# A change to a kernel

A Trainium2 kernel in Tile. Each change is traced through the code before it is run; then its result is given, and at the end why.

## The inputs

From the reference program:

~~~python
kernel_name = 'mk_decoder_preln_d4_seqx_r8_7ec63b'
~~~

The reference program's inputs, by name, type and shape:

~~~text
x: float32 [1, 1024, 128]
ctx_1024: float32 [1, 6404, 128]
mask_BxS2_bf1: bool [1, 6404]
mask_Bx1x1xS2_ik0: int32 [1, 1, 1, 6404]
L0_attn_W_Q: float32 [128, 128]
L0_attn_W_K: float32 [128, 128]
L0_attn_W_V: float32 [128, 128]
L0_attn_W_O: float32 [128, 128]
L0_xattn_Wq: float32 [128, 1024]
L0_xattn_bq: float32 [1024]
L0_xattn_Wk: float32 [128, 1024]
L0_xattn_bk: float32 [1024]
L0_xattn_Wv: float32 [128, 1024]
L0_xattn_bv: float32 [1024]
L0_xattn_Wo: float32 [1024, 128]
L0_xattn_bo: float32 [128]
L0_ffn_w1_w: float32 [512, 128]
L0_ffn_w1_s: float32 [512]
L0_ffn_w2_w: float32 [512, 128]
L0_ffn_w2_s: float32 [512]
L0_ffn_h1_w: float32 [512, 512]
L0_ffn_h1_s: float32 [512]
L0_ffn_h2_w: float32 [512, 512]
L0_ffn_h2_s: float32 [512]
L0_ffn_w3_w: float32 [128, 512]
L0_ffn_w3_s: float32 [128]
L1_attn_Wq: float32 [128, 1024]
L1_attn_bq: float32 [1024]
L1_attn_Wk: float32 [128, 1024]
L1_attn_bk: float32 [1024]
L1_attn_Wv: float32 [128, 1024]
L1_attn_bv: float32 [1024]
L1_attn_Wo: float32 [1024, 128]
L1_attn_bo: float32 [128]
L1_xattn_Wq: float32 [128, 128]
L1_xattn_Wkv: float32 [128, 256]
L1_ffn_W1: float32 [512, 128]
L1_ffn_b1: float32 [512]
L1_ffn_W2: float32 [128, 512]
L1_ffn_b2: float32 [128]
L2_attn_W_in: float32 [192, 128]
L2_attn_W_gate: float32 [192, 128]
L2_attn_conv_w: float32 [192, 1, 4]
L2_attn_conv_b: float32 [192]
L2_attn_W_out: float32 [128, 192]
L2_attn_rg_in_w: float32 [192, 192]
L2_attn_rg_in_b: float32 [192]
L2_attn_rg_gate_w: float32 [192, 192]
L2_attn_rg_gate_b: float32 [192]
L2_attn_forget_lambda: float32 [192]
L2_attn_mlp_gate_w: float32 [192, 128]
L2_attn_mlp_up_w: float32 [192, 128]
L2_attn_mlp_down_w: float32 [128, 192]
L2_attn_norm1_w: float32 [128]
L2_attn_norm2_w: float32 [128]
L2_xattn_Wq: float32 [128, 128]
L2_xattn_Wk: float32 [128, 128]
L2_xattn_Wv: float32 [128, 128]
L2_xattn_Wo: float32 [128, 128]
L2_ffn_sim_matrix: float32 [128, 16]
L2_ffn_gates: float32 [16]
L2_ffn_q_proj: float32 [16, 128, 128]
L2_ffn_k_proj: float32 [16, 128, 128]
L2_ffn_v_proj: float32 [16, 128, 128]
L2_ffn_o_proj: float32 [16, 128, 128]
L3_attn_W_Q: float32 [8, 16, 16]
L3_attn_W_K: float32 [8, 16, 16]
L3_attn_W_V: float32 [8, 16, 16]
L3_attn_W_G: float32 [128, 128]
L3_attn_W_O: float32 [128, 128]
L3_attn_gn_weight: float32 [128]
L3_attn_gn_bias: float32 [128]
L3_xattn_Wq: float32 [128, 128]
L3_xattn_bq: float32 [128]
L3_xattn_Wk: float32 [128, 128]
L3_xattn_bk: float32 [128]
L3_xattn_Wv: float32 [128, 128]
L3_xattn_bv: float32 [128]
L3_xattn_Wo: float32 [128, 128]
L3_xattn_bo: float32 [128]
L3_ffn_gate: float32 [128, 8]
L3_ffn_experts_w1: float32 [8, 128, 512]
L3_ffn_experts_w2: float32 [8, 512, 128]
L3_ffn_experts_w3: float32 [8, 128, 512]
~~~

## The kernel

This version passes the check below. Parts that the changes do not touch are left out, as marked.

~~~python
import math
from contextlib import ExitStack
import numpy as np
import concourse.bass as bass
import concourse.tile as tile
from concourse import mybir
from concourse.masks import make_identity, make_causal_mask
F32 = mybir.dt.float32
BF16 = mybir.dt.bfloat16
I32 = mybir.dt.int32
U8 = mybir.dt.uint8
AF = mybir.ActivationFunctionType
ALU = mybir.AluOpType
AX = mybir.AxisListType
PSUM = bass.MemoryType.PSUM
P = 128
S = 1024
NT = S // P
D = 128
NK = 6404
NKT = (NK + P - 1) // P
BANK = 512
# ... lines 23 to 42 left out
def _pack(*parts):
    out = np.zeros((P, sum(a.shape[1] for a in parts)), np.float32)
    at = 0
    for a in parts:
        out[:a.shape[0], at:at + a.shape[1]] = a
        at += a.shape[1]
    return out
def _constants():
    c = {}
    f = np.float32
    cols = np.zeros((P, 4), f)
    p = np.arange(P)
# ... lines 55 to 58 left out
    c["c_first"] = (p % 8 == 0).astype(f)[None, :]
    c["c_iota"] = np.arange(16, dtype=f)
    inv = (f(10000.0) ** (f(-2.0) * np.arange(4, dtype=f) / f(8))).astype(f)
    ang = (np.arange(S, dtype=f)[:, None] * inv).astype(f).astype(np.float64)
    cos, sin = np.repeat(np.cos(ang), 2, 1).T, np.repeat(np.sin(ang), 2, 1).T
    sin = sin * np.where(np.arange(8) % 2 == 0, -1.0, 1.0)[:, None]
    c["c_rope"] = np.tile(np.concatenate([cos, sin], 1), (4, 1)).astype(f)
    scale = (np.arange(0, 16, 2, dtype=f) + f(0.4 * 16)) / f(1.4 * 16)
    pos = np.arange(S, dtype=f)
    scl = (scale[None, :].astype(np.float64) ** (pos / f(512.0))[:, None]).astype(f)
    inv = (f(1.0) / f(10000.0) ** (np.arange(8, dtype=f) / f(8))).astype(f)
    ang = (pos[:, None] * inv[None, :]).astype(f).astype(np.float64)
    sign = np.where(np.arange(16) % 2 == 0, -1.0, 1.0)[:, None]
    t = np.zeros((32, 4, S), f)
    for i, k in ((0, scl), (2, (f(1.0) / scl).astype(f))):
        t[:16, i] = np.repeat(np.cos(ang) * k, 2, 1).T
        t[:16, i + 1] = np.repeat(np.sin(ang) * k, 2, 1).T * sign
    c["c_xpos"] = t.reshape(32, -1)
    gam = (1.0 - np.exp(np.linspace(math.log(1.0 / 32.0), math.log(1.0 / 512.0), 8))).astype(f)
    diff = np.arange(S)[None, :] - np.arange(P)[:, None]
# ... lines 79 to 86 stand in the diff
    g = _constants()
    g["x"] = a["x"].reshape(S, D)
    g["ctxT"] = a["ctx_1024"].reshape(NK, D).T
    for name, src in (("mask0", "mask_BxS2_bf1"), ("mask3", "mask_Bx1x1xS2_ik0")):
        m = np.zeros(NKT * P, a[src].dtype)
        m[:NK] = a[src].reshape(NK)
        g[name] = m.view(np.int32).reshape(NKT, -1)
    wq, wk = a["L0_attn_W_Q"].T, a["L0_attn_W_K"].T
    g["A1"] = _pack(wq, _swap(wq), wk, _swap(wk), a["L0_attn_W_V"].T, a["L0_attn_W_O"].T)
# ... lines 96 to 101 left out
    g["F1"] = _pack(a[n + "w1_w"].T, a[n + "w2_w"].T, _chunks(a[n + "w3_w"].T),
                    *(_col(a[n + k + "_s"]) for k in ("w1", "w2", "h1", "h2")))
    g["F2"] = _chunks(a[n + "h1_w"].T)
    g["F3"] = _chunks(a[n + "h2_w"].T)
# ... lines 106 to 110 left out
    g["C_bv"], g["C_bo"] = a[n + "bv"], a[n + "bo"]
    g["D1"] = _pack(a["L1_xattn_Wq"], a["L1_xattn_Wkv"])
    n = "L1_ffn_"
    g["G1"] = _pack(a[n + "W1"].T, _chunks(a[n + "W2"].T), _col(a[n + "b1"]))
    g["G_b2"] = a[n + "b2"]
    n = "L2_attn_"
    g["H1"] = _pack(
        a[n + "W_in"].T, a[n + "W_gate"].T, a[n + "mlp_gate_w"].T, a[n + "mlp_up_w"].T,
        _chunks(a[n + "W_out"].T, 96), _chunks(a[n + "mlp_down_w"].T, 96),
        _chunks(a[n + "rg_in_w"].T, 96), _chunks(a[n + "rg_gate_w"].T, 96),
        _col(a[n + "norm1_w"]), _col(a[n + "norm2_w"]), _chunks(a[n + "conv_w"].reshape(192, 4), 96),
# ... lines 122 to 155 left out
class Decoder:
    def __init__(self, ctx, tc, I):
        self.tc, self.nc, self.I = tc, tc.nc, I
# ... lines 159 to 161 left out
        self.sm = ctx.enter_context(tc.tile_pool(name="sm", bufs=2))
# ... lines 163 to 166 left out
        self.ident = b.tile([P, P], F32, name="ident")
        make_identity(nc, self.ident)
        self.ones = b.tile([P, P], F32, name="ones")
# ... lines 170 to 177 left out
        self.xT = b.tile([P, S], F32, name="xT")
        self.some = b.tile([P, 2], F32, name="some")
        self.w3 = b.tile([P, 770], F32, name="w3")
        self.held = ExitStack()
        self.flip = 0
    def weights(self, *parts):
        w = self.wp.tile([P, WCOLS], F32, tag="w", name="w_" + parts[0])
        at = 0
# ... lines 186 to 196 left out
    def matmul(self, *a, **k):
        return self.tc.keep_in_program_order(self.nc.tensor.matmul(*a, **k))
    def copy(self, out, in_):
        self.flip ^= 1
        if self.flip:
            self.nc.vector.tensor_copy(out, in_)
        else:
            self.nc.scalar.copy(out, in_)
    def m(self, ps):
        return ps.tile([P, BANK], F32, tag="m", name="m")
    def transposed(self, ps, dst, src, scale=None):
# ... lines 208 to 217 left out
    def normalised(self, out, src):
        nc = self.nc
        st = self.sm.tile([P, NT, 6], F32, tag="st", name="st")
        mv = self.sm.tile([P, NT, 2], F32, tag="mv", name="mv")
# ... lines 222 to 241 left out
    def add_bias(self, b):
        self.nc.vector.tensor_tensor(self.x, self.x, b[:, None, :].to_broadcast([P, NT, D]), ALU.add)
    def add_product(self, ps, pairs):
        nc = self.nc
        for h in range(2):
# ... lines 247 to 252 left out
            xs = self.x[:, 4 * h:4 * h + 4, :].rearrange("p t d -> p (t d)")
# ... lines 254 to 261 left out
    def small_core(self, ps, pool, qT, kT, v, nk, oT, weigh):
        nc = self.nc
        vw = v.shape[3]
        for h in range(2):
            acc = ps.tile([P, BANK], F32, tag="acc", name="acc")
            nc.vector.memset(acc, 0.0)
            kts = range(4 * (h + 1))
            late = []
            def values(t, off, w, ps_):
                for j in range(4):
                    nc.tensor.matmul(acc[32 * j:32 * j + vw, off:off + w], lhsT=v[:, t, j, :], rhs=ps_[j // 2][:, j % 2, :w],
                                     start=t == kts[0], stop=t == kts[-1], tile_position=(0, 32 * j))
            for t in kts:
                q0 = max(t * P, h * BANK)
                w = (h + 1) * BANK - q0
                ss = [ps.tile([P, 2, BANK], F32, tag="s", name="s") for _ in range(2)]
# ... lines 278 to 291 left out
    def small_out(self, ps, pool, o, w):
        oT = pool.tile([P, S], F32, tag="ofT", name="ofT", bufs=1)
        self.transposed(ps, oT, o)
        self.add_product(ps, [(oT, w)])
    def small_values(self, ps, v, srcT, w, nk, hd, bias=None):
        nc = self.nc
        nkt = (nk + P - 1) // P
        per = BANK // (4 * hd)
        for t0 in range(0, nkt, per):
            m = self.m(ps)
            ts = range(t0, min(t0 + per, nkt))
# ... lines 303 to 318 left out
    def rotated(self, ps, pool, out, w, ws, cos, sin, scale=None):
# ... lines 320 to 322 left out
        for o, wt, tab in ((a, w, cos), (b, ws, sin)):
# ... lines 324 to 333 left out
        w = pool.tile([P, n, S], F32, tag="tab", name="w_tab", bufs=1)
# ... lines 335 to 337 left out
    def wide_attention(self, ps, pool, qT, kT, v, nk, take, fill=iter(())):
# ... lines 339 to 345 left out
        def maxima(h, neg):
            mx = pool.tile([P, 4, nch], F32, tag="mx", name="mx")
            for c in range(nch):
                a, b = c * BANK, min((c + 1) * BANK, nk)
                for t in range(4):
                    q0 = h * BANK + t * P
                    m = self.m(ps)
                    nc.tensor.matmul(m[:, :b - a], lhsT=qT[:, q0:q0 + P], rhs=kT[:, a:b], start=True, stop=True)
                    nc.vector.tensor_reduce(mx[:, t, c:c + 1], m[:, :b - a], AX.X, ALU.max)
                    yield
            r = pool.tile([P, 4], F32, tag="r", name="r")
            part = pool.tile([P, 4], BF16, tag="part", name="part")
            nc.vector.tensor_reduce(r, mx, AX.X, ALU.max, negate=True)
            for i in range(3):
                nc.vector.tensor_copy(part, r)
                nc.vector.tensor_copy(mpad[:, :, i], part)
                if i < 2:
                    nc.vector.tensor_tensor(r, r, part, ALU.subtract)
            m = self.m(ps)
            for t in range(4):
                nc.tensor.transpose(m[:, t * P:(t + 1) * P], mpad[:, t, :], self.ident)
            nc.vector.tensor_copy(neg, m)
        negs = [pool.tile([P, BANK], BF16, tag="neg", name="neg") for _ in range(2)]
# ... lines 369 to 371 left out
        for h in range(2):
            hs = slice(h * BANK, (h + 1) * BANK)
            beside = maxima(1, negs[1]) if h == 0 else iter(())
            acc = ps.tile([P, BANK], F32, tag="acc", name="acc")
            tot = pool.tile([P, BANK], F32, tag="tot", name="tot")
            late = []
            def values(t, n, p):
                nc.tensor.matmul(acc, lhsT=v[:n, t, :], rhs=p[:n, :], start=t == 0, stop=t == nkt - 1)
# ... lines 380 to 396 left out
            oT = pool.tile([P, BANK], F32, tag="oT", name="oT")
# ... lines 398 to 403 left out
            rd = pool.tile([P, 4], F32, tag="rd", name="rd")
# ... lines 405 to 407 left out
    def l0_attn(self):
        nc, tc = self.nc, self.tc
        w = self.weights("A1")
        wv, wo = w[:, 512:640], w[:, 640:768]
        kd = self.dram.tile([P, 8, S], BF16, name="kd0")
        qd = self.dram.tile([P, 8, S], BF16, name="qd0")
        with tc.tile_pool(name="a", bufs=2) as pool:
# ... lines 415 to 426 left out
            with tc.tile_pool(name="a0", bufs=2) as pool0, tc.tile_pool(name="a0_ps", bufs=2, space=PSUM) as ps0:
# ... lines 428 to 434 left out
                cos, sin = self.tables(pool0, "c_rope")
# ... lines 436 to 452 left out
            with tc.tile_pool(name="a1", bufs=2) as pool1, tc.tile_pool(name="a1_ps", bufs=2, space=PSUM) as ps0:
                ps = _Psum(ps0, m2=2, s=3, acc=1)
                def maxima(n):
                    if n < 8:
                        return self.pairs_max(ps, pool1, qPs[n % 4], kPs[n % 4], n // 4, mpad, S, causal)
                    return ()
# ... lines 459 to 461 left out
                for n in range(8):
                    g, h = n % 4, n // 4
                    oT = pool1.tile([P, BANK], F32, tag="oT", name="oT")
                    self.pairs_core(ps, pool1, qPs[g], kPs[g], v, g, h, oT, AF.Exp, 64, maxima(n + 1), causal=causal)
                    self.pairs_norm(ps, pool1, oT, o, g, h)
            with tc.tile_pool(name="a2", bufs=2) as pool2, tc.tile_pool(name="a2_ps", bufs=2, space=PSUM) as ps0:
                self.small_out(_Psum(ps0, m=8), pool2, o, wo)
    def key_mask(self, ps, pool, name, dt):
        nc = self.nc
        raw = pool.tile([NKT, self.I[name].shape[1]], I32, tag="raw", name="raw", bufs=1)
        nc.sync.dma_start(out=raw, in_=self.I[name])
# ... lines 473 to 475 left out
        nc.tensor.transpose(m[:, :NKT], rows, self.ident[:NKT, :NKT])
# ... lines 477 to 480 left out
    def mask_row(self, out, rows, t0=0, n=NK):
        nc, full = self.nc, n // P
        if full:
            nc.sync.dma_start(out=out[:, :full * P].rearrange("o (t p) -> o t p", p=P), in_=rows[t0:t0 + full, :])
        if n % P:
            nc.sync.dma_start(out=out[:, full * P:n], in_=rows[t0 + full:t0 + full + 1, :n % P])
    def l0_xattn(self):
        nc, tc = self.nc, self.tc
        w1, w2, w3 = self.weights("B1"), self.weights("B2", "B_bv", "B_bo"), self.weights("B3")
        wq, wk, bq, bk = w1[:, :1024], w1[:, 1024:2048], w1[:, 2048:2056], w1[:, 2056:2064]
        wv, bv, bo = w2[:, :1024], w2[:, 1024:2048], w2[:, 2048:2176]
        chunks = (NK + BANK - 1) // BANK
        with tc.tile_pool(name="b", bufs=2) as pool, tc.tile_pool(name="b_ps", bufs=2, space=PSUM) as ps0:
            ps = _Psum(ps0, m=3, s=2, acc=1)
            rows, keep = self.key_mask(ps, pool, "mask0", U8)
            drop = pool.tile([P, NKT], F32, tag="drop", name="drop", bufs=1)
            nc.vector.tensor_scalar(drop, keep, 0.0, NEG, ALU.is_equal, ALU.mult)
# ... lines 498 to 504 stand in the diff
                nc.vector.tensor_copy(bars[:, a:b], m[:, :b - a])
            three = pool.tile([P, P], BF16, tag="three", name="three", bufs=1)
            nc.gpsimd.memset(three, 0.0)
            for h in range(2):
                nc.gpsimd.memset(three[64 * h:64 * h + 3, :], 1.0)
# ... lines 510 to 512 left out
            self.add_bias(bo)
            def keys_of(p):
                hs_ = slice(p * P, (p + 1) * P)
                qT = pool.tile([P, S], F32, tag="qT", name="qT")
                kT = pool.tile([P, NK], F32, tag="kT", name="kT")
                def steps():
                    for _, hs, m in self.hidden(ps, [wq[:, hs_]], [self.xT]):
                        nc.vector.tensor_scalar(qT[:, hs], m, bq[:, p:p + 1], 0.125, ALU.add, ALU.mult)
                    for c in range(chunks):
                        a, b = c * BANK, min((c + 1) * BANK, NK)
                        m = self.m(ps)
                        nc.tensor.matmul(m[:, :b - a], lhsT=wk[:, hs_], rhs=self.ctxT[:, a:b], start=True, stop=True)
# ... lines 525 to 531 stand in the diff
                for c in range(chunks):
                    if fill:
                        next(fill, None)
                    a, b = c * BANK, min((c + 1) * BANK, NK)
                    for t in range(4):
                        q0 = hf * BANK + t * P
                        ms = [self.m(ps), self.m(ps)]
                        for j, m in enumerate(ms):
                            r = slice(64 * j, 64 * j + 64)
                            nc.tensor.matmul(m[:, :b - a], lhsT=qT[r, q0:q0 + P], rhs=kT[r, a:b], start=True, stop=True)
                        for j, m in enumerate(ms):
                            junk = pool.tile([P, BANK], F32, tag="junk", name="junk", bufs=1)
                            nc.vector.tensor_tensor_reduce(junk[:, :b - a], m[:, :b - a], bars[:, a:b], 1.0, -3.0e38,
                                                           ALU.add, ALU.max, mx[:, t, j, c:c + 1])
                        yield
# ... lines 547 to 552 stand in the diff
                    nc.vector.tensor_copy(mp[:, :, :, i], part)
                    if i < 2:
                        nc.vector.tensor_tensor(r, r, part, ALU.subtract)
                m = self.m(ps)
                for t in range(4):
                    nc.tensor.transpose(m[:, t * P:(t + 1) * P], mpad[:, t, :], self.ident)
                nc.vector.tensor_copy(neg, m)
            def fill_values(v, p, t0):
                ts = range(t0, min(t0 + 4, NKT))
                m = self.m(ps)
                for i, t in enumerate(ts):
                    n = min(P, NK - t * P)
                    nc.tensor.matmul(m[:n, i * P:(i + 1) * P], lhsT=self.ctxT[:, t * P:t * P + n],
                                     rhs=wv[:, p * P:(p + 1) * P], start=True, stop=True)
                full = sum((t + 1) * P <= NK for t in ts)
                for lo, cnt, n in ((0, full, P), (full, len(ts) - full, NK % P)):
                    if cnt:
                        nc.vector.tensor_tensor(
# ... lines 571 to 580 stand in the diff
                        for j in range(2):
                            nc.tensor.matmul(acc[64 * j:64 * j + 64, :], lhsT=v[:n, t, 64 * j:64 * j + 64], rhs=pr[:n, j, :],
                                             start=t == 0, stop=t == NKT - 1, tile_position=(0, 64 * j))
                    late.clear()
                if hf == 0:
                    fill_values(v, p, 0)
                for t0 in range(0, NKT, 2):
                    new = []
                    for t in range(t0, min(t0 + 2, NKT)):
                        n = min(P, NK - t * P)
# ... lines 591 to 605 stand in the diff
                    values()
                    for t, n, pr in ps_:
                        if t == 0:
                            nc.gpsimd.tensor_copy(tot, pr)
                        else:
                            nc.gpsimd.tensor_tensor(tot[:n], tot[:n], pr[:n], ALU.add)
                    late += ps_
                    if hf == 0 and t0 % 4 == 0 and t0 + 4 < NKT:
# ... lines 614 to 648 stand in the diff
        sc = [w1[:, 1536 + 4 * i:1540 + 4 * i] for i in range(4)]
        s3 = w1[:, 1552:1680]
        with tc.tile_pool(name="f", bufs=2) as pool, tc.tile_pool(name="f_ps", bufs=2, space=PSUM) as ps0:
            ps = _Psum(ps0, m=8)
            self.layernorm(ps)
            h1 = pool.tile([P, 4, S], F32, tag="h", name="h1")
            for c in range(4):
                cs = slice(c * P, (c + 1) * P)
                a, b = self.hidden(ps, [w1[:, cs]], [self.xT]), self.hidden(ps, [w1[:, 512:1024][:, cs]], [self.xT])
# ... lines 658 to 662 left out
            for k, w in ((2, w2), (3, w3)):
# ... lines 664 to 669 left out
            for h in range(2):
# ... lines 671 to 677 left out
                nc.vector.tensor_tensor(y, m.rearrange("p (t d) -> p t d", d=P),
                                        s3[:, None, :].to_broadcast([P, 4, P]), ALU.mult)
                xs = self.x[:, 4 * h:4 * h + 4, :]
                nc.vector.tensor_tensor(xs, xs, y, ALU.add)
    def l1_attn(self):
        nc, tc = self.nc, self.tc
# ... lines 684 to 776 stand in the diff
        with tc.tile_pool(name="d", bufs=2) as pool, tc.tile_pool(name="d_ps", bufs=2, space=PSUM) as ps0:
            ps = _Psum(ps0, m=4, s=3, acc=1)
            kT = pool.tile([P, NK], F32, tag="kT", name="kT", bufs=1)
            v = pool.tile([P, NKT, P], F32, tag="v", name="v", bufs=1)
            qT = pool.tile([P, S], F32, tag="qT", name="qT", bufs=1)
            for c in range(0, NK, BANK):
# ... lines 783 to 785 left out
                self.copy(kT[:, c:c + n], m[:, :n])
            self.layernorm(ps)
            for _, hs, m in self.hidden(ps, [w[:, :128]], [self.xT]):
                nc.vector.tensor_scalar(qT[:, hs], m, 1.0 / math.sqrt(128.0), None, ALU.mult)
            def fill():
                for t0 in range(0, NKT, 4):
                    m = self.m(ps)
                    ts = range(t0, min(t0 + 4, NKT))
                    for i, t in enumerate(ts):
# ... lines 795 to 797 left out
                    full = sum((t + 1) * P <= NK for t in ts)
                    for lo, cnt, n in ((0, full, P), (full, len(ts) - full, NK % P)):
                        if cnt:
                            nc.scalar.copy(v[:n, t0 + lo:t0 + lo + cnt, :],
                                           m[:n, lo * P:(lo + cnt) * P].rearrange("p (t r) -> p t r", r=P))
                    yield
            def take(t, o, rd):
                nc.vector.scalar_tensor_tensor(self.x[:, t, :], o, rd, self.x[:, t, :], ALU.mult, ALU.add)
            self.wide_attention(ps, pool, qT, kT, v, NK, take, fill())
    def l1_ffn(self):
        nc, tc = self.nc, self.tc
        w = self.weights("G1", "G_b2")
        with tc.tile_pool(name="g", bufs=2) as pool, tc.tile_pool(name="g_ps", bufs=2, space=PSUM) as ps0:
            ps = _Psum(ps0, m=8)
            wt = pool.tile([P, 2, 512], F32, tag="wt", name="wt", bufs=1)
            for i in range(2):
                src = w[:, 512 * i:512 * i + 512]
                tot = pool.tile([P, 1], F32, tag="tot", name="tot")
# ... lines 816 to 835 left out
    def l2_attn(self):
# ... lines 837 to 842 left out
        with tc.tile_pool(name="h", bufs=1) as pool, tc.tile_pool(name="h_ps", bufs=2, space=PSUM) as ps0:
# ... lines 844 to 848 left out
            def beside(n):
# ... lines 850 to 911 left out
            def onto(dst, src, wt):
                for h in range(2):
                    m = self.m(ps)
                    for i in range(4):
                        t = 4 * h + i
                        for c in range(2):
                            nc.tensor.matmul(m[:, i * P:(i + 1) * P], lhsT=src[:, c, t * P:(t + 1) * P],
                                             rhs=wt[:, c * P:(c + 1) * P], start=c == 0, stop=c == 1)
                    d = dst[:, 4 * h:4 * h + 4, :].rearrange("p t d -> p (t d)")
                    nc.vector.tensor_tensor(d, d, m, ALU.add)
# ... lines 922 to 945 left out
    def split_keys(self, ps, pool, w, kd, bk=None, mask=None):
# ... lines 947 to 961 left out
        for c in range((NK + BANK - 1) // BANK):
# ... lines 963 to 973 left out
            if mask is not None:
                row = pool.tile([1, BANK], F32, tag="row", name="row", bufs=1)
# ... lines 976 to 983 left out
    def all_values(self, ps, v, w, copy):
        nc = self.nc
        for t0 in range(0, NKT, 4):
            m = self.m(ps)
            ts = range(t0, min(t0 + 4, NKT))
            for i, t in enumerate(ts):
                n = min(P, NK - t * P)
                nc.tensor.matmul(m[:n, i * P:(i + 1) * P], lhsT=self.ctxT[:, t * P:t * P + n], rhs=w, start=True, stop=True)
            full = sum((t + 1) * P <= NK for t in ts)
            for lo, cnt, n in ((0, full, P), (full, len(ts) - full, NK % P)):
                if cnt:
                    copy(v[:n, t0 + lo:t0 + lo + cnt, :, 0:8],
                         m[:n, lo * P:(lo + cnt) * P].rearrange("p (t h r) -> p t h r", h=16, r=8))
            yield
    def pairs_read(self, tiles, src, g, n):
        step = 4 * BANK
        for a in range(0, n, step):
            b = min(a + step, n)
            for i, t in enumerate(tiles):
                at = 16 * (2 * g + i)
                self.nc.sync.dma_start(out=t[:, a:b], in_=src[at:at + 16, :, a:b].rearrange("p i c -> (p i) c"))
    def pairs_max(self, ps, pool, qP, kP, h, mpad, nk=NK, causal=None):
# ... lines 1006 to 1041 left out
    def pairs_core(self, ps, pool, qP, kP, v, g, h, oT, func, rows, beside=None, between=None, causal=None):
        nc = self.nc
        acc = ps.tile([P, BANK], F32, tag="acc", name="acc")
# ... lines 1045 to 1047 left out
        beside = iter(beside or ())
        late = []
        nk = NK if causal is None else (h + 1) * BANK
        nkt = (nk + P - 1) // P
        def values(t, n, off, ws):
            for j in range(4):
                matmul(acc[32 * j:32 * j + v.shape[3], off:], lhsT=v[:n, t, 4 * g + j, :], rhs=ws[j][:n, :BANK - off],
                       start=t == 0, stop=t == nkt - 1, tile_position=(0, 32 * j))
# ... lines 1056 to 1101 left out
        mv = m.rearrange("p (t j r) -> p t j r", t=4, r=32)
        rd = pool.tile([P, 4, 4], F32, tag="rd", name="rd")
# ... lines 1104 to 1106 left out
    def l2_xattn(self):
# ... lines 1108 to 1115 left out
        with tc.tile_pool(name="e", bufs=2) as pool, tc.tile_pool(name="e_ps", bufs=2, space=PSUM) as ps0:
# ... lines 1117 to 1151 left out
                    oT = pool.tile([P, BANK], F32, tag="oT", name="oT")
# ... lines 1153 to 1177 left out
                nxt = pool.tile([P, NT, e], F32, tag="nxt", name="nxt", bufs=1)
# ... lines 1179 to 1187 left out
    def l2_ffn(self):
        nc, tc = self.nc, self.tc
        wq, wk, wv = self.weights("M_q", "M_sim", "M_gates"), self.weights("M_k"), self.weights("M_v")
# ... lines 1191 to 1193 left out
        with tc.tile_pool(name="m", bufs=2) as pool:
            wgt = pool.tile([P, NT, E], F32, tag="wgt", name="wgt", bufs=1)
            qT = pool.tile([P, S], F32, tag="qT", name="qT", bufs=1)
            kT = pool.tile([P, S], F32, tag="kT", name="kT", bufs=1)
# ... lines 1198 to 1226 left out
            with tc.tile_pool(name="m_ps", bufs=2, space=PSUM) as ps0:
# ... lines 1228 to 1277 left out
            with tc.tile_pool(name="m_ps2", bufs=2, space=PSUM) as ps0:
# ... lines 1279 to 1282 left out
            with tc.tile_pool(name="m_ps3", bufs=2, space=PSUM) as ps0:
# ... lines 1284 to 1288 left out
    def l3_attn(self):
# ... lines 1290 to 1294 left out
        wv, wg, wo = w[:, 1024:1152], w[:, 1152:1280], w[:, 1280:1408]
        gw, gb = w[:, 1408:1536], w[:, 1536:1664]
        with tc.tile_pool(name="r", bufs=2) as pool, tc.tile_pool(name="r_ps", bufs=2, space=PSUM) as ps0:
# ... lines 1298 to 1308 left out
                qT = pool.tile([P, S], F32, tag="qT", name="qT")
                kT = pool.tile([P, S], F32, tag="kT", name="kT")
# ... lines 1311 to 1315 left out
                oT = pool.tile([P, S], F32, tag="oT", name="oT", bufs=1)
# ... lines 1317 to 1329 left out
            st = pool.tile([P, 64], F32, tag="st", name="st", bufs=1)
# ... lines 1331 to 1349 left out
    def l3_xattn(self):
# ... lines 1351 to 1353 left out
        bv, bo = w[:, 514:642], w[:, 642:770]
        qd = self.dram.tile([P, 8, S], BF16, name="qd3")
        with tc.tile_pool(name="x", bufs=2) as pool:
# ... lines 1357 to 1363 left out
            with tc.tile_pool(name="x0", bufs=2) as pool0, tc.tile_pool(name="x0_ps", bufs=2, space=PSUM) as ps0:
# ... lines 1365 to 1384 left out
            with tc.tile_pool(name="x1", bufs=2) as pool1, tc.tile_pool(name="x1_ps", bufs=2, space=PSUM) as ps0:
                ps = _Psum(ps0, m2=2, s=3, acc=1)
                def maxima(n):
                    if n < 8:
                        return self.pairs_max(ps, pool1, qPs[n // 2], kPs[n // 2 % 2], n % 2, mpad)
                    return ()
                for n in range(8):
                    g, h = n // 2, n % 2
                    oT = pool1.tile([P, BANK], F32, tag="oT", name="oT")
# ... lines 1394 to 1397 left out
            with tc.tile_pool(name="x2", bufs=2) as pool2, tc.tile_pool(name="x2_ps", bufs=2, space=PSUM) as ps0:
# ... lines 1399 to 1401 left out
    def l3_ffn(self):
# ... lines 1403 to 1405 left out
        with tc.tile_pool(name="y", bufs=2) as pool, tc.tile_pool(name="y_ps", bufs=2, space=PSUM) as ps0:
# ... lines 1407 to 1446 left out
class _Psum:
    def __init__(self, pool, **bufs):
        self.pool, self.bufs = pool, bufs
    def tile(self, shape, dtype, tag, name):
        return self.pool.tile(shape, dtype, tag=tag, name=name, bufs=self.bufs[tag])
LAYERS = ["l0_attn", "l0_xattn", "l0_ffn", "l1_attn", "l1_xattn", "l1_ffn",
          "l2_attn", "l2_xattn", "l2_ffn", "l3_attn", "l3_xattn", "l3_ffn"]
def build(tc, I, out, layers=LAYERS):
# ... lines 1455 to 1472 left out
    I = {k: nc.dram_tensor("in_" + k, v.shape, mybir.dt.from_np(v.dtype), kind="ExternalInput").ap()
         for k, v in arrays.items()}
# ... lines 1475 to 1479 left out
~~~

## The check

Each version is built for the chip and then run in the instruction-level simulator with its race detector on. The run must end, and the outputs must be finite and agree with the reference within bounds. A version can fail by a data race, a semaphore race, a deadlock, NaN or inf, wrong values, a read of memory that it has not written, or a refusal by the build. The simulator fills memory that was never written with NaN and refuses most reads of bytes that still belong to an earlier tile. Tile gives a tile its slot at its first write; tiles of one tag take their slots in the order in which the code first writes them, while other ready work may be reordered; a deadlock over slots is found when the kernel is built.

## Change 1, to the kernel above

~~~diff
--- before.py
+++ after.py
@@ -79,8 +79,9 @@
     dec = gam.astype(np.float64)[None, :, None] ** np.maximum(diff, 0)[:, None, :]
     c["c_decay"] = np.where(diff[:, None, :] >= 0, dec, 0.0).astype(f).reshape(P, -1)
     th = (f(math.pi / (2.0 * S)) * np.arange(S, dtype=f)).astype(np.float64)
-    dist = np.where(diff >= 0, np.cos(math.pi / (2.0 * S) * diff), 0.0)
-    c["c_cosw"] = np.concatenate([dist, np.tile(np.cos(th), (P, 1)), np.tile(np.sin(th), (P, 1))], 1).astype(f)
+    dist = np.where(diff >= 0, np.cos(math.pi / (2.0 * S) * diff), 0.0)[:, :P]
+    c["c_cosw"] = np.concatenate([dist, np.tile(np.cos(th), (P, 1)), np.tile(np.sin(th), (P, 1)),
+                                  np.cos(th).reshape(NT, P).T, np.sin(th).reshape(NT, P).T], 1).astype(f)
     return c
 def _layout(inp):
     a = {k: np.asarray(v) for k, v in inp.items()}
@@ -498,7 +499,7 @@
             bars = pool.tile([P, NK], BF16, tag="bars", name="bars", bufs=1)
             for c in range(chunks):
                 a, b = c * BANK, min((c + 1) * BANK, NK)
-                row = pool.tile([1, BANK], F32, tag="oT", name="row")
+                row = pool.tile([1, BANK], F32, tag="oT", name="row", bufs=1)
                 self.mask_row(row[:, :b - a], rows, 4 * c, b - a)
                 m = self.m(ps)
                 nc.tensor.matmul(m[:, :b - a], lhsT=self.ones[0:1, :], rhs=row[:, :b - a], start=True, stop=True)
@@ -525,7 +526,7 @@
                         nc.scalar.activation(kT[:, a:b], m[:, :b - a], AF.Identity, bias=bk[:, p:p + 1])
                         yield
                 return qT, kT, steps()
-            def maxima(qT, kT, fill, hf, neg):
+            def maxima(qT, kT, fill, hf, neg, every):
                 mx = pool.tile([P, 4, 2, 13], F32, tag="mx", name="mx")
                 if fill:
                     next(fill)
@@ -547,6 +548,13 @@
                 r = pool.tile([P, 4, 2], F32, tag="r", name="r", bufs=1)
                 part = pool.tile([P, 4, 2], BF16, tag="part", name="part", bufs=1)
                 nc.vector.tensor_reduce(r, mx, AX.X, ALU.max, negate=True)
+                for j in range(2):
+                    m = self.m(ps)
+                    for t in range(4):
+                        d = pool.tile([P, P], F32, tag="diag", name="diag")
+                        nc.vector.tensor_scalar(d, self.ident, r[:, t, j:j + 1], None, ALU.mult)
+                        nc.tensor.matmul(m[:, t * P:(t + 1) * P], lhsT=self.ones, rhs=d, start=True, stop=True)
+                    nc.scalar.copy(every[:, j, :], m)
                 mp = mpad.rearrange("p t (j r) -> p t j r", r=64)
                 for i in range(3):
                     nc.vector.tensor_copy(part, r)
@@ -571,10 +579,10 @@
                             v[:n, t0 + lo:t0 + lo + cnt, :],
                             m[:n, lo * P:(lo + cnt) * P].rearrange("p (t r) -> p t r", r=P),
                             bv[:n, None, p * P:(p + 1) * P].to_broadcast([n, cnt, P]), ALU.add)
-            def core(p, hf, qT, kT, neg, v, beside):
+            def core(p, hf, qT, kT, neg, every, v, beside, before):
                 hs = slice(hf * BANK, (hf + 1) * BANK)
                 acc = ps.tile([P, BANK], F32, tag="acc", name="acc")
-                tot = pool.tile([P, 2, BANK], F32, tag="tot", name="tot", bufs=1)
+                tot = pool.tile([P, 2, BANK], F32, tag="tot", name="tot")
                 late = []
                 def values():
                     for t, n, pr in late:
@@ -591,15 +599,18 @@
                         s = ps.tile([P, 2, BANK], F32, tag="s", name="s")
                         for j in range(2):
                             r = slice(64 * j, 64 * j + 64)
-                            nc.tensor.matmul(s[:n, j, :], lhsT=kT[r, t * P:t * P + n], rhs=qT[r, hs], start=True, stop=False)
+                            nc.tensor.matmul(s[:n, j, :], lhsT=kT[r, t * P:t * P + n], rhs=qT[r, hs], start=True, stop=t > t0)
                         new.append((t, n, s))
-                    for t, n, s in new:
+                    for t, n, s in new[:1]:
                         for j in range(2):
                             r = slice(64 * j, 64 * j + 64)
                             nc.tensor.matmul(s[:n, j, :], lhsT=three[r, :n], rhs=neg[r, :], start=False, stop=True)
                     ps_ = []
                     for t, n, s in new:
-                        pr = pool.tile([P, 2, BANK], F32, tag="p", name="p", bufs=5)
+                        pr = pool.tile([P, 2, BANK], F32, tag="p", name="p", bufs=4)
+                        if t > t0:
+                            nc.vector.tensor_tensor(pr[:n], s[:n], every[:n], ALU.add)
+                            s = pr
                         nc.scalar.activation(pr[:n], s[:n], AF.Exp, bias=drop[:n, t:t + 1], scale=keep[:n, t:t + 1])
                         ps_.append((t, n, pr))
                     next(beside, None)
@@ -614,35 +625,49 @@
                         fill_values(v, p, t0 + 4)
                     if t0 + 2 < NKT:
                         next(beside, None)
+                    if t0 == 2 and before:
+                        before()
                 values()
-                m = self.m(ps)
-                for j in range(2):
-                    nc.tensor.matmul(m[64 * j:64 * j + 64, :], lhsT=self.ones[:, :64], rhs=tot[:, j, :], start=True,
-                                     stop=True, tile_position=(0, 64 * j))
-                oT = pool.tile([P, BANK], F32, tag="oT", name="oT")
-                nc.vector.reciprocal(oT, m)
-                nc.vector.tensor_tensor(oT, oT, acc, ALU.mult)
-                m = self.m(ps)
-                for i in range(4):
-                    nc.tensor.matmul(m[:, i * P:(i + 1) * P], lhsT=oT[:, i * P:(i + 1) * P],
-                                     rhs=w3[:, p * P:(p + 1) * P], start=True, stop=True)
-                xs = self.x[:, 4 * hf:4 * hf + 4, :].rearrange("p t d -> p (t d)")
-                nc.vector.tensor_tensor(xs, xs, m, ALU.add)
+                oT = pool.tile([P, BANK], F32, tag="oT", name="oT", bufs=1)
+                nc.vector.tensor_copy(oT, acc)
+                def end():
+                    m = self.m(ps)
+                    for j in range(2):
+                        for t in range(4):
+                            nc.tensor.matmul(m[:, 4 * j + t:4 * j + t + 1], lhsT=tot[:, j, t * P:(t + 1) * P],
+                                             rhs=self.ones[:, 0:1], start=True, stop=True)
+                    rd = pool.tile([P, 8], F32, tag="rd", name="rd")
+                    nc.vector.reciprocal(rd, m[:, 0:8])
+                    ms = [self.m(ps), self.m(ps)]
+                    for t in range(4):
+                        for j in range(2):
+                            r = slice(64 * j, 64 * j + 64)
+                            nc.tensor.matmul(ms[j][:, t * P:(t + 1) * P], lhsT=oT[r, t * P:(t + 1) * P],
+                                             rhs=w3[r, p * P:(p + 1) * P], start=True, stop=True)
+                    for t in range(4):
+                        for j in range(2):
+                            x = self.x[:, 4 * hf + t, :]
+                            nc.vector.scalar_tensor_tensor(x, ms[j][:, t * P:(t + 1) * P], rd[:, 4 * j + t:4 * j + t + 1], x,
+                                                           ALU.mult, ALU.add)
                 _run(beside)
+                return end
             def next_max(n, now):
                 if n == 16:
                     return None, iter(())
                 neg = pool.tile([P, BANK], BF16, tag="neg", name="neg")
+                every = pool.tile([P, 2, BANK], F32, tag="every", name="every")
                 qT, kT, fill = now[:2] + (None,) if n % 2 else keys_of(n // 2)
-                return (qT, kT, neg), maxima(qT, kT, fill, n % 2, neg)
+                return (qT, kT, neg, every), maxima(qT, kT, fill, n % 2, neg, every)
             cur, steps = next_max(0, None)
             _run(steps)
+            end = None
             for n in range(16):
                 if n % 2 == 0:
                     v = pool.tile([P, NKT, P], F32, tag="v", name="v", bufs=1)
                 nxt, steps = next_max(n + 1, cur)
-                core(n // 2, n % 2, *cur, v, steps)
+                end = core(n // 2, n % 2, *cur, v, steps, end)
                 cur = nxt
+            end()
     def l0_ffn(self):
         nc, tc = self.nc, self.tc
         w1, w2, w3 = self.weights("F1", "F_s3"), self.weights("F2"), self.weights("F3")
@@ -684,93 +709,131 @@
         w1, w2, w3 = self.weights("C1"), self.weights("C2", "C_bv", "C_bo"), self.weights("C3")
         wq, wk, bq, bk = w1[:, :1024], w1[:, 1024:2048], w1[:, 2048:2056], w1[:, 2056:2064]
         wv, bv, bo = w2[:, :1024], w2[:, 1024:2048], w2[:, 2048:2176]
+        VW = 65
         with tc.tile_pool(name="c", bufs=2) as pool, tc.tile_pool(name="c_ps", bufs=2, space=PSUM) as ps0:
-            ps = _Psum(ps0, m=2, s=2, acc=1)
-            tab = pool.tile([P, 3, S], F32, tag="tab", name="tab", bufs=1)
-            nc.sync.dma_start(out=tab, in_=self.I["c_cosw"].rearrange("p (k s) -> p k s", k=3))
-            near, cos, sin = tab[:, 0, :], tab[:, 1, :], tab[:, 2, :]
-            same = pool.tile([P, 2], F32, tag="same", name="same", bufs=1)
-            nc.gpsimd.memset(same, 0.0)
-            for j in range(2):
-                nc.gpsimd.memset(same[64 * j:64 * j + 64, j:j + 1], 1.0)
+            ps = _Psum(ps0, m=6, acc=1)
+            tab = pool.tile([P, P + 2 * S + 2 * NT], F32, tag="tab", name="tab", bufs=1)
+            nc.sync.dma_start(out=tab, in_=self.I["c_cosw"])
+            near = tab[:, :P]
+            turn = [tab[:, P + i * S:P + (i + 1) * S] for i in range(2)]
+            turn_tok = [tab[:, P + 2 * S + i * NT:P + 2 * S + (i + 1) * NT] for i in range(2)]
             self.layernorm(ps)
-            self.add_bias(bo)
-            v = pool.tile([P, NT, 1024], F32, tag="v", name="v", bufs=1)
-            for t in range(NT):
+            v = pool.tile([P, NT, 16, VW], F32, tag="v", name="v", bufs=1)
+            nc.gpsimd.memset(v[:, :, :, 64:65], 1.0)
+            def all_values():
                 for hf in range(2):
                     hs = slice(hf * BANK, (hf + 1) * BANK)
-                    m = self.m(ps)
-                    nc.tensor.matmul(m, lhsT=self.xT[:, t * P:(t + 1) * P], rhs=wv[:, hs], start=True, stop=True)
-                    nc.vector.tensor_tensor(v[:, t, hs], m, bv[:, hs], ALU.add)
-            def prepared(p):
+                    for t in range(NT):
+                        m = self.m(ps)
+                        nc.tensor.matmul(m, lhsT=self.xT[:, t * P:(t + 1) * P], rhs=wv[:, hs], start=True, stop=True)
+                        nc.vector.tensor_tensor(v[:, t, 8 * hf:8 * hf + 8, :64], m.rearrange("p (h d) -> p h d", d=64),
+                                                bv[:, hs].rearrange("p (h d) -> p h d", d=64), ALU.add)
+            def projected(p):
                 cs = slice(p * P, (p + 1) * P)
                 qT = pool.tile([P, S], F32, tag="qT", name="qT")
                 kT = pool.tile([P, S], F32, tag="kT", name="kT")
                 for o, w, b in ((kT, wk, bk), (qT, wq, bq)):
                     for _, hs, m in self.hidden(ps, [w[:, cs]], [self.xT]):
                         nc.scalar.activation(o[:, hs], m, AF.Relu, bias=b[:, p:p + 1])
-                z = []
-                for i, tb in enumerate((cos, sin)):
-                    a = pool.tile([P, S], F32, tag="za", name="za")
-                    b = pool.tile([P, S], F32, tag="zb", name="zb")
-                    nc.gpsimd.tensor_tensor(a, kT, tb, ALU.mult)
-                    nc.vector.tensor_tensor_scan(b, self.ones[:, 0:1].to_broadcast([P, S]), a, 0.0, ALU.mult, ALU.add)
-                    nc.gpsimd.tensor_tensor(b, b, tb, ALU.mult)
-                    z.append(b)
-                den = pool.tile([P, S], F32, tag="den", name="den")
-                nc.gpsimd.tensor_tensor(den, z[0], z[1], ALU.add)
-                nc.gpsimd.tensor_tensor(den, den, qT, ALU.mult)
-                return qT, kT, den
-            def core(p, qT, kT, den):
-                acc = ps.tile([P, S], F32, tag="acc", name="acc")
-                late = []
-                def values(t, lo, hi, pr):
-                    for j in range(2):
-                        nc.tensor.matmul(acc[64 * j:64 * j + 64, lo:hi], lhsT=v[:, t, p * P + 64 * j:p * P + 64 * j + 64],
-                                         rhs=pr[:, j, :hi - lo], start=t == 0, stop=t == 4 * (lo // BANK) + 3,
-                                         tile_position=(0, 64 * j))
-                for t in range(NT):
-                    for hf in range(t // 4, 2):
-                        lo, hi = max(t * P, hf * BANK), (hf + 1) * BANK
-                        w, at = hi - lo, lo - t * P
-                        s = ps.tile([P, 2, BANK], F32, tag="s", name="s")
+                k = pool.tile([P, NT, P], F32, tag="k", name="k")
+                for hf in range(2):
+                    m = self.m(ps)
+                    for i in range(4):
+                        t = 4 * hf + i
+                        nc.tensor.transpose(m[:, i * P:(i + 1) * P], kT[:, t * P:(t + 1) * P], self.ident)
+                    nc.scalar.copy(k[:, 4 * hf:4 * hf + 4, :].rearrange("p t d -> p (t d)"), m)
+                qs = []
+                for i, tb in enumerate(turn):
+                    a = pool.tile([P, S], F32, tag="q%d" % i, name="qt")
+                    nc.gpsimd.tensor_tensor(a, qT, tb, ALU.mult)
+                    qs.append(a)
+                return qT, kT, k, qs
+            def summed(p, k):
+                vt = pool.tile([P, NT, 2, 2, VW], F32, tag="vt", name="vt")
+                for i, tb in enumerate(turn_tok):
+                    nc.gpsimd.tensor_tensor(vt[:, :7, :, i, :], v[:, :7, 2 * p:2 * p + 2, :],
+                                            tb[:, :7, None, None].to_broadcast([P, 7, 2, VW]), ALU.mult)
+                st = pool.tile([P, 7, 2 * VW], F32, tag="st", name="st")
+                for t0 in range(0, 7, 3):
+                    m = self.m(ps)
+                    ts = range(t0, min(t0 + 3, 7))
+                    for t in ts:
                         for j in range(2):
+                            nc.tensor.matmul(m[64 * j:64 * j + 64, (t - t0) * 2 * VW:(t - t0 + 1) * 2 * VW],
+                                             lhsT=k[:, t, 64 * j:64 * j + 64],
+                                             rhs=vt[:, t, j, :, :].rearrange("p c d -> p (c d)"),
+                                             start=True, stop=True, tile_position=(0, 64 * j))
+                    for t in ts:
+                        mt = m[:, (t - t0) * 2 * VW:(t - t0 + 1) * 2 * VW]
+                        if t == 0:
+                            nc.vector.tensor_copy(st[:, 0, :], mt)
+                        else:
+                            nc.vector.tensor_tensor(st[:, t, :], mt, st[:, t - 1, :], ALU.add)
+                return st
+            acc = ps.tile([P, S], F32, tag="acc", name="acc")
+            for hf in range(2):
+                nc.tensor.matmul(acc[:, hf * BANK:(hf + 1) * BANK], lhsT=self.ones[0:1, :],
+                                 rhs=bo[0:1, None, :].to_broadcast([1, 4, P]), start=True, stop=False)
+            def core(p, qT, kT, qs, st):
+                o = pool.tile([P, NT, 2, 64], F32, tag="o", name="o")
+                prs = []
+                for t0 in range(0, NT, 4):
+                    ss = [self.m(ps), self.m(ps)]
+                    for i in range(4):
+                        ts = slice((t0 + i) * P, (t0 + i + 1) * P)
+                        for j, m in enumerate(ss):
                             r = slice(64 * j, 64 * j + 64)
-                            nc.tensor.matmul(s[:, j, :w], lhsT=kT[r, t * P:(t + 1) * P], rhs=qT[r, lo:hi], start=True, stop=True)
-                        pr = pool.tile([P, 2, BANK], F32, tag="p", name="p", bufs=3)
-                        nc.vector.tensor_tensor(pr[:, :, :w], s[:, :, :w], near[:, None, at:at + w].to_broadcast([P, 2, w]),
-                                                ALU.mult)
-                        late.append((t, lo, hi, pr))
-                        if len(late) > 1:
-                            values(*late.pop(0))
-                values(*late.pop(0))
-                m = self.m(ps)
-                for t in range(NT):
-                    nc.tensor.matmul(m[:, 2 * t:2 * t + 2], lhsT=den[:, t * P:(t + 1) * P], rhs=same, start=True, stop=True)
-                rd = pool.tile([P, 2 * NT], F32, tag="rd", name="rd")
-                nc.vector.tensor_scalar(rd, m[:, :2 * NT], 1e-6, None, ALU.max)
-                nc.vector.reciprocal(rd, rd)
+                            nc.tensor.matmul(m[:, i * P:(i + 1) * P], lhsT=kT[r, ts], rhs=qT[r, ts], start=True, stop=True)
+                    for m in ss:
+                        pr = pool.tile([P, 4, P], F32, tag="p", name="p", bufs=5)
+                        nc.vector.tensor_tensor(pr, m.rearrange("p (n q) -> p n q", q=P),
+                                                near[:, None, :].to_broadcast([P, 4, P]), ALU.mult)
+                        prs.append(pr)
+                rd = pool.tile([P, 2, NT], F32, tag="rd", name="rd")
+                for t0 in range(0, NT, 4):
+                    ms = [self.m(ps), self.m(ps)]
+                    for i in range(4):
+                        t, at = t0 + i, slice(i * VW, (i + 1) * VW)
+                        for j, m in enumerate(ms):
+                            nc.tensor.matmul(m[:, at], lhsT=prs[t0 // 2 + j][:, i, :], rhs=v[:, t, 2 * p + j, :],
+                                             start=True, stop=t == 0)
+                        for c in range(2 if t else 0):
+                            for j, m in enumerate(ms):
+                                r = slice(64 * j, 64 * j + 64)
+                                nc.tensor.matmul(m[:, at], lhsT=qs[c][r, t * P:(t + 1) * P],
+                                                 rhs=st[r, t - 1, c * VW:(c + 1) * VW], start=False, stop=c == 1)
+                    for j, m in enumerate(ms):
+                        mv = m[:, :4 * VW].rearrange("p (t d) -> p t d", d=VW)
+                        rt = rd[:, j, t0:t0 + 4]
+                        nc.vector.tensor_scalar(rt, mv[:, :, 64], 1e-6, None, ALU.max)
+                        nc.vector.reciprocal(rt, rt)
+                        nc.vector.tensor_tensor(o[:, t0:t0 + 4, j, :], mv[:, :, :64], rt[:, :, None].to_broadcast([P, 4, 64]), ALU.mult)
+                return o
+            def onto(p, o):
                 oT = pool.tile([P, S], F32, tag="oT", name="oT")
                 for hf in range(2):
-                    hs = slice(hf * BANK, (hf + 1) * BANK)
-                    nc.scalar.copy(oT[:, hs], acc[:, hs])
-                for t in range(0, NT, 2):
-                    ms = [self.m(ps), self.m(ps)]
-                    for i in range(2):
-                        for j in range(2):
-                            r = slice(64 * j, 64 * j + 64)
-                            nc.tensor.matmul(ms[j][:, i * P:(i + 1) * P], lhsT=oT[r, (t + i) * P:(t + i + 1) * P],
-                                             rhs=w3[r, p * P:(p + 1) * P], start=True, stop=True)
-                    for i in range(2):
-                        for j in range(2):
-                            x = self.x[:, t + i, :]
-                            nc.vector.scalar_tensor_tensor(x, ms[j][:, i * P:(i + 1) * P], rd[:, 2 * (t + i) + j:2 * (t + i) + j + 1],
-                                                           x, ALU.mult, ALU.add)
-            cur = prepared(0)
+                    m = self.m(ps)
+                    for i in range(4):
+                        nc.tensor.transpose(m[:, i * P:(i + 1) * P], o[:, 4 * hf + i].rearrange("p j d -> p (j d)"), self.ident)
+                    nc.scalar.copy(oT[:, hf * BANK:(hf + 1) * BANK], m)
+                for t in range(NT):
+                    nc.tensor.matmul(acc[:, t * P:(t + 1) * P], lhsT=oT[:, t * P:(t + 1) * P], rhs=w3[:, p * P:(p + 1) * P],
+                                     start=False, stop=p == 7 and t % 4 == 3)
+            cur = projected(0)
+            all_values()
+            sums = summed(0, cur[2])
+            o = None
             for p in range(8):
-                nxt = prepared(p + 1) if p < 7 else None
-                core(p, *cur)
-                cur = nxt
+                nxt = projected(p + 1) if p < 7 else None
+                if o is not None:
+                    onto(p - 1, o)
+                nsums = summed(p + 1, nxt[2]) if p < 7 else None
+                o = core(p, cur[0], cur[1], cur[3], sums)
+                cur, sums = nxt, nsums
+            onto(7, o)
+            for hf in range(2):
+                xs = self.x[:, 4 * hf:4 * hf + 4, :].rearrange("p t d -> p (t d)")
+                nc.vector.tensor_tensor(xs, xs, acc[:, hf * BANK:(hf + 1) * BANK], ALU.add)
     def l1_xattn(self):
         nc, tc = self.nc, self.tc
         w = self.weights("D1")
~~~

### Trace

1. The hunks, in order.
- `_constants`: `dist` is cut to 128 columns, and token-major cos/sin ([128, 8] each) are appended. `c_cosw` becomes 128+2048+16 = 2192 wide.
- `l0_xattn`, `row`: tag "oT" gets `bufs=1`.
- `maxima`: new argument `every`. A new block writes `d` (tag "diag"), two `m` tiles and `every[:, j, :]`.
- `core`: `tot` goes to 2 slots and "p" from 5 to 4. Odd key tiles skip the `three` matmul and add `every` on VectorE.
- The tail becomes `end()`, deferred to `t0 == 2` of the next core. `oT` has `bufs=1`, and `rd` is new.
- `l1_attn` is rewritten as chunked linear attention, with PSUM `m=6, acc=1`, new tiles `k`, `q0`, `q1`, `vt`, `st`, `o`, and one long `acc` group.

2. Constants. `tab` is `P + 2*S + 2*NT` = 2192, equal to the table. `np.cos(th).reshape(NT, P).T[p, t]` is the value at token t·128+p, matching the token-major `v`. `near[p, s]` is cos(s−p) for s ≥ p, with key on the partition and query on the column, as `lhsT=kT, rhs=qT` produces. Shapes and meaning agree.

3. Does `every` hold what the `three` matmul added? `r[q, t, j]` is the negated maximum. `d = ident * r[:, t, j]` is diagonal, and `ones.T @ d` puts r[q] in column q on all 128 partitions. So `every[:, j, t*128+q]` is −max of head j, the layout of `s[:, j, :]`. The block stands before the loop that subtracts `part` from `r`, so Tile orders the reads first. Even tiles use a three-piece bf16 sum and odd tiles the fp32 value, which differ by about one fp32 rounding. The `Exp` scale multiplies s − max in both paths.

4. Flags of `s`. For t0=0, tile 0 has `stop=False` and is closed by `three`; tile 1 has `start=True, stop=True`. NKT = 51, so t0=50 holds only tile 50 (n = 6404 − 6400 = 4), which takes the `three` path. The add reads one PSUM input, `s[:n]`, and one SBUF input; the activation then runs in place on `pr`. All are legal.

5. "p" with 4 slots. Trip t0 writes two `pr` while the two of the previous trip wait in `late`: 4 live. Those are released by `values()` and the GpSimd adds. `values()` needs `acc`, `v` and tiles already written, so the next pair finds slots.

6. `neg` and `every`, 2 slots. Core n reads tile n while `maxima(n+1)` writes tile n+1 into the slot core n−1 has finished with. The writes come at the generator's end, and `_run(beside)` traces them before core n+1 reads. For n=0, `_run(steps)` does it. At n=15 `next_max` returns `None, iter(())`.

7. The deferred `end()`.
- `tot`: core n+1 writes the second slot at t=0, `end` n reads the first at t0=2, core n+2 reuses it later. Two slots suffice.
- `oT`: written at the close of core n, read at t0=2 of core n+1, rewritten at that core's close. One slot suffices, and all `row` tiles precede it.
- `acc` (one slot) is released by `tensor_copy(oT, acc)`.
- `m=3`: `end` takes three tiles. The generator yields only after both its `m` tiles have readers traced, so no slot is held across the yield.
- Values: `lhsT=tot[:, j, block]` with a ones column gives the sum per query on the partition, in column 4j+t, and `rd[:, 4*j+t]` is read back the same way. Values: `ms[0]` and `ms[1]` take row tiles 0 and 64 in separate banks; the Trainium skill's "PSUM — Partial Sum Buffer" says that different row tiles are not able to access the same bank at the same time.
- The one-column fp32 matmul is new in `l0_xattn`; on a builder check of it the Trainium skill does not say.

8. SBUF of pool "b", bytes per partition. Added: `every` 8192, `tot` 4096, "diag" 1024, `rd` at most 64. Removed: "p" 4096, "oT" 2048. Net +7232. Visible after the change: `kT` 51232, `v` 26112, "p" 16384, `bars` 12808, `qT`, `tot`, `every` 8192 each, "oT", `junk`, `neg` 2048 each, and about 2800 in small tiles: roughly 140000. The base and weight pools are left out, so the total cannot be formed. That `row` and "p" were trimmed shows a tight budget; this stays open.

9. `l1_attn` space. PSUM is 6 banks of `m` plus `acc` [128, 1024] fp32 in 2 banks: 8. SBUF: `tab` 8768, `v` 33280, `vt` 16640, six [128, 1024] tags at 8192 each plus `o` 8192, `st` 7280, "p" 10240: about 133500, below pool "b".

10. Arithmetic. cos(a−b) = cos a cos b + sin a sin b. `vt[:, t, j, i]` is v times the key-side factor, `st[:, t]` is the prefix sum over tiles 0..t of kᵀ·vt, head j on partitions 64j. `core` reads `st[r, t-1]` with `qs[c][r]`, so query tile t gets all earlier tiles, and the diagonal tile comes from `prs`. The index `t0 // 2 + j` gives 0, 1 for t0=0 and 2, 3 for t0=4, the append order. Column 64 of `v` is 1.0, so `mv[:, :, 64]` is the denominator, clamped at 1e-6 as before.

11. Written before read. `vt` tile 7 is never written, and `summed` reads only t ≤ 6. `st` blocks end at column 3·130 = 390 ≤ 512, both partition halves written. `core` reads `m[:, :260]`, all written. `all_values()` precedes `summed(0)`.

12. Groups in `ms[j]`. For each i, one `start=True` matmul and its two accumulations finish before the next `start` clears the bank's bits, and matmuls run in program order. Finished groups keep their data.

13. Row tiles in one bank? In `ms[1]` a full-height matmul is followed by row-64 matmuls. In `acc` the K=1 seed is followed much later by K=128 matmuls. The collision measured concerns different row tiles of one tiling mode; each bank here sees one 64-row tile only. The full-height matmul uses overlapping array rows. The passing kernel's same-bank chains use equal rows, so the detector's treatment of this mixed chain remains a residual risk.

14. `acc`. The seed with `start=True` covers each whole bank and sets all bits with `bo` repeated four times; the `start=False` matmuls add. No other `start` lands in those banks. `stop` falls at t=3 and 7 for p=7, the last write of each bank. `add_bias(bo)` is removed, so the bias enters once.

15. Slots across p. `projected(p+1)` runs while `cur` is live (2 slots); `onto(p-1)` releases `o` before `core(p)`; `sums` and `nsums` take two `st` slots; four `pr` fit in five. No cycle forms.

16. Weighing. No printed line gives a certain fault. Possible ones, in order met: SBUF refusal in pool "b", a builder refusal of a new matmul form, then a bank report on `ms[1]`. The riskiest new access is `end()` reading `tot` of the previous core, closed by `tot` taking the pool's two slots. The version should pass.

Verdict before the run: it passes the check (chance of passing: 66 in 100).

### Result

The version passed the check.

## Why change 1 passed

A near version failed with a data race:

~~~text
PsumBankConflict: PSUM bank conflict (core 0): PE WRITE(m_19580) and the earlier PE WRITE(m_19580) both use PSUM bank 0, partitions 0-31, and nothing orders them: the earlier instruction is PE instruction #9395 and engine PE is only synchronized with PE instructions through #9380. PSUM collision: two Tensor Engine matmuls from different row tiles (stationary operands at SBUF partitions 0 and 64, tiling mode 64x128) write the same PSUM bank quadrant (partitions 0-127 and 0-127) without ordering. The PE array runs different row tiles of one tiling mode concurrently; on trn2 this is NRT error 1004 (PSUM_COLLISION) at 4 or more fp32 columns per matmul and silently wrong sums at 1-2 columns.
[cut]
~~~

From that version to this one (the hunks that bear on the fault; 2 others are left out):

~~~diff
--- before.py
+++ after.py
@@ -773,41 +772,41 @@
                 return st
             acc = ps.tile([P, S], F32, tag="acc", name="acc")
+            for hf in range(2):
+                nc.tensor.matmul(acc[:, hf * BANK:(hf + 1) * BANK], lhsT=self.ones[0:1, :],
+                                 rhs=bo[0:1, None, :].to_broadcast([1, 4, P]), start=True, stop=False)
             def core(p, qT, kT, qs, st):
                 o = pool.tile([P, NT, 2, 64], F32, tag="o", name="o")
                 prs = []
-                for t0 in range(0, NT, 2):
-                    s = self.m(ps)
-                    for i in range(2):
+                for t0 in range(0, NT, 4):
+                    ss = [self.m(ps), self.m(ps)]
+                    for i in range(4):
                         ts = slice((t0 + i) * P, (t0 + i + 1) * P)
-                        for j in range(2):
+                        for j, m in enumerate(ss):
                             r = slice(64 * j, 64 * j + 64)
-                            at = (2 * i + j) * P
-                            nc.tensor.matmul(s[:, at:at + P], lhsT=kT[r, ts], rhs=qT[r, ts], start=True, stop=True)
-                    pr = pool.tile([P, 4, P], F32, tag="p", name="p", bufs=5)
-                    nc.vector.tensor_tensor(pr, s.rearrange("p (n q) -> p n q", q=P), near[:, None, :].to_broadcast([P, 4, P]),
-                                            ALU.mult)
-                    prs += [(pr, 0), (pr, 2)]
-                rd = pool.tile([P, NT, 2], F32, tag="rd", name="rd")
-                for t0 in range(0, NT, 3):
-                    ts = range(t0, min(t0 + 3, NT))
-                    m = self.m(ps)
-                    n = len(ts)
-                    for t in ts:
-                        pr, n0 = prs[t]
-                        at = [((t - t0) * 2 + j) * VW for j in range(2)]
-                        for j in range(2):
-                            nc.tensor.matmul(m[:, at[j]:at[j] + VW], lhsT=pr[:, n0 + j, :], rhs=v[:, t, 2 * p + j, :],
+                            nc.tensor.matmul(m[:, i * P:(i + 1) * P], lhsT=kT[r, ts], rhs=qT[r, ts], start=True, stop=True)
+                    for m in ss:
+                        pr = pool.tile([P, 4, P], F32, tag="p", name="p", bufs=5)
+                        nc.vector.tensor_tensor(pr, m.rearrange("p (n q) -> p n q", q=P),
+                                                near[:, None, :].to_broadcast([P, 4, P]), ALU.mult)
+                        prs.append(pr)
+                rd = pool.tile([P, 2, NT], F32, tag="rd", name="rd")
+                for t0 in range(0, NT, 4):
+                    ms = [self.m(ps), self.m(ps)]
+                    for i in range(4):
+                        t, at = t0 + i, slice(i * VW, (i + 1) * VW)
+                        for j, m in enumerate(ms):
+                            nc.tensor.matmul(m[:, at], lhsT=prs[t0 // 2 + j][:, i, :], rhs=v[:, t, 2 * p + j, :],
                                              start=True, stop=t == 0)
-                        if t:
-                            for i in range(2):
-                                for j in range(2):
-                                    r = slice(64 * j, 64 * j + 64)
-                                    nc.tensor.matmul(m[:, at[j]:at[j] + VW], lhsT=qs[i][r, t * P:(t + 1) * P],
-                                                     rhs=st[r, t - 1, i * VW:(i + 1) * VW], start=False, stop=i == 1)
-                    mv = m[:, :2 * n * VW].rearrange("p (t j d) -> p t j d", j=2, d=VW)
-                    rt = rd[:, t0:t0 + n, :]
-                    nc.vector.tensor_scalar(rt, mv[:, :, :, 64], 1e-6, None, ALU.max)
-                    nc.vector.reciprocal(rt, rt)
-                    nc.vector.tensor_tensor(o[:, t0:t0 + n], mv[:, :, :, :64], rt[:, :, :, None].to_broadcast([P, n, 2, 64]), ALU.mult)
+                        for c in range(2 if t else 0):
+                            for j, m in enumerate(ms):
+                                r = slice(64 * j, 64 * j + 64)
+                                nc.tensor.matmul(m[:, at], lhsT=qs[c][r, t * P:(t + 1) * P],
+                                                 rhs=st[r, t - 1, c * VW:(c + 1) * VW], start=False, stop=c == 1)
+                    for j, m in enumerate(ms):
+                        mv = m[:, :4 * VW].rearrange("p (t d) -> p t d", d=VW)
+                        rt = rd[:, j, t0:t0 + 4]
+                        nc.vector.tensor_scalar(rt, mv[:, :, 64], 1e-6, None, ALU.max)
+                        nc.vector.reciprocal(rt, rt)
+                        nc.vector.tensor_tensor(o[:, t0:t0 + 4, j, :], mv[:, :, :64], rt[:, :, None].to_broadcast([P, 4, 64]), ALU.mult)
                 return o
             def onto(p, o):
~~~

The easiest place to break is `core` of `l1_attn`, where two heads sit on SBUF partitions 0 to 63 and 64 to 127, so `lhsT=kT[r, ts]` selects two row tiles. The message states the rule, and the Trainium skill's "PSUM — Partial Sum Buffer" agrees: two TensorE writes from different row tiles of one tiling mode into one bank × quadrant collide, and queue order does not separate them.

The near version took one tile, `s = self.m(ps)`, and wrote both heads into `s[:, at:at + P]`, 128 columns each on all 128 partitions. That fits the message: both writes to `m_19580`, stationary operands at partitions 0 and 64, mode 64x128. The message does not name the pair. It is likely this one, which is traced first; the `qs`/`st` matmuls into one `m` have the same shape of fault (not run separately).

This version takes `ss = [self.m(ps), self.m(ps)]` and `ms = [self.m(ps), self.m(ps)]` and writes under `for j, m in enumerate(...)`. An `m` tile is [128, 512] fp32, a whole 2048-byte bank, so each row tile has its own. The new `end()` does the same with `ms[j]`. Before the change, `s[:, j, :w]` gave each head a bank.

Each `ms[j]` also finishes one group before the next `start=True` clears the bank's bits.

The trace in hindsight. One clause of step 13 is false, as shown below; the other steps hold. Steps 7 and 13 decided it: each bank of `ms` receives one 64-row tile. The sums recount: +7232 bytes in pool "b", 133552 for the tiles that step 9 lists in pool "c" (133680 with `rd`, which it left out), 8 PSUM banks in `l1_attn`.

The trace did not test the score pair `ss` for banks, the likely site of the near version's conflict, and step 16 ranked `tot` as riskiest instead.

Step 8 rested on left-out pools. Step 13's "same-bank chains use equal rows" is false: `values` in `wide_attention` and in `l0_xattn` accumulates into `acc` with `lhsT=v[:n, t, ...]`, 128 rows for the full key tiles and 4 rows for tile 50. Those printed chains all start at partition 0, so only a chain whose shorter operand starts at partition 64, as in `ms[1]`, has no match in the printed lines.

The result settles that pool "b" fits, that the build takes the one-column matmul, and that the detector accepts the mixed-height chain in `ms[1]`. That chain on the chip: not run.

To carry over. When a change packs per-head matmuls whose `lhsT` starts at different SBUF partitions (0 and 64 here) into PSUM, check every such pair for a separate bank per row tile. Different columns of one bank are not enough.
